# A change to a kernel

A Trainium2 kernel in raw Bass. Each change is traced through the code before it is run; then its result is given, and at the end why.

## The inputs

The reference program's inputs, by name, type and shape:

~~~text
x: float32 [4, 256, 128]
ctx_1024: float32 [4, 1601, 128]
fside_BxSxS2_0: float32 [4, 256, 1601]
mask_Bx1x1xS2_ff0: float32 [4, 1, 1, 1601]
L0_attn_Wqkv: float32 [384, 128]
L0_attn_Wo: float32 [128, 128]
L0_xattn_Wq: float32 [4, 128, 16, 64]
L0_xattn_Wk: float32 [4, 128, 16, 64]
L0_xattn_Wv: float32 [4, 128, 16, 64]
L0_xattn_Wo: float32 [4, 16, 64, 128]
L0_xattn_Wth: float32 [4, 1, 32]
L0_xattn_bth: float32 [4, 32]
L0_xattn_Wto: float32 [4, 32, 1]
L0_xattn_bto: float32 [4, 1]
L0_xattn_Wf1: float32 [4, 128, 512]
L0_xattn_bf1: float32 [4, 512]
L0_xattn_Wf2: float32 [4, 512, 128]
L0_xattn_bf2: float32 [4, 128]
L0_ffn_Wg: float32 [8, 128]
L0_ffn_W1: float32 [8, 256, 128]
L0_ffn_W2: float32 [8, 128, 256]
L0_ffn_W3: float32 [8, 256, 128]
~~~

## The kernel

This version passes the check below. Parts that the changes do not touch are left out, as marked.

~~~python
from contextlib import ExitStack
import concourse.bass as bass
from concourse import mybir
F32 = mybir.dt.float32
F32R = mybir.dt.float32r
ALU = mybir.AluOpType
ACT = mybir.ActivationFunctionType
P = 128
B, S, D, T = 4, 256, 128, 1601
FT = S // P
L, HEADS, HD, HID = 4, 16, 64, 32
STEPS = L * B
PAIRS = HEADS // 2
UNITS = HEADS * FT
TT = -(-T // P)
LAST = T - (TT - 1) * P
TE = T + T % 2
TG = 4
CUT = 1024
FILT, FB = 512, 4
SH, SHD, GH = 16, 8, 4
SG = SH // GH
E, EH, CAP = 8, 256, 128
TOK = B * S
TILES = TOK // P
BIG = 3.0e38
START = ["XN1", "Q0", "QK0"]
OPENING = [(None, "VO", "Q"), (None, "QK0"), ("PV",), ("PV",)]
MIDDLE = [("PV", "VO", "Q"), ("PV", "QK"), ("PV", "OT"), ("PV", "Y")]
FINAL = [("PV", "VO"), ("PV", "XN1"), ("PV", "OT", "Q"), ("PV", "Y", "QK")]
SECOND = [("PV", "VO", "Q", "XN2"), ("PV", "QK", "H0"), ("PV", "OT", "H1"), ("PV", "Y", "Y2", "Y3")]
def flat(kind):
    return [name for slot in kind for name in slot if name]
AHEAD = 2
PER_PAIR = len(flat(MIDDLE))
OPENED = len(START) + len(flat(OPENING)) + PER_PAIR
AT_FINAL = PER_PAIR * (PAIRS - 1 - AHEAD)
AT_FIRST = AT_FINAL + len(flat(FINAL))
AT_SECOND = AT_FIRST + PER_PAIR
TASKS = AT_SECOND + len(flat(SECOND))
assert TASKS % 2 == 0
NORMS = 2
CHAIN_SA = 3 + 4
CHAIN_STEP = 2 * 4 + 1
def task_number(s, local):
    return OPENED + s * TASKS + local
def opening(emit):
    first = len(START)
    emit(0, 0, 0, OPENING, first, first % 2, first - 1)
    second = first + len(flat(OPENING))
    emit(0, 1, 1, MIDDLE, second, second % 2, first + flat(OPENING).index("QK0"))
def turn_of(s, emit, each_j):
    def one(step, p, parity, kind, local, odd, qk_local):
        emit(step, p, parity, kind, task_number(s, local), (OPENED + odd) % 2, task_number(s, qk_local))
    qk = flat(MIDDLE).index("QK")
    with each_j(0, (PAIRS - 1 - AHEAD) // 2) as j:
        for half in range(2):
            one(s, 2 * j + AHEAD + half, half, MIDDLE, 2 * PER_PAIR * j + PER_PAIR * half, PER_PAIR * half,
                2 * PER_PAIR * j + PER_PAIR * (half - 1) + qk)
    one(s, PAIRS - 2, 0, MIDDLE, AT_FINAL - PER_PAIR, AT_FINAL - PER_PAIR, AT_FINAL - 2 * PER_PAIR + qk)
    one(s, PAIRS - 1, 1, FINAL, AT_FINAL, AT_FINAL, AT_FINAL - PER_PAIR + qk)
    one(s + 1, 0, 0, MIDDLE, AT_FIRST, AT_FIRST, AT_FINAL + flat(FINAL).index("QK"))
    one(s + 1, 1, 1, SECOND, AT_SECOND, AT_SECOND, AT_FIRST + qk)
def pair_of(name, p, parity):
    if name in ("Q", "QK", "QK0"):
        return p + 1, 1 - parity
    if name in ("OT", "Y"):
        return p - 1, 1 - parity
    return p, parity
def weights_row(s, p):
    step, pair = (s, p) if p < PAIRS else (s + 1, p - PAIRS)
    return (step // B * PAIRS + pair) % (L * PAIRS)
def build(nc, d):
    with ExitStack() as ctx:
        def sb(name, shape):
            return ctx.enter_context(nc.sbuf_tensor(name, shape, F32))
        def sem(name):
            return ctx.enter_context(nc.semaphore(name))
        psum = ctx.enter_context(nc.psum_tensor("banks", [P, 8, 512], F32))
# ... lines 80 to 84 left out
        xs = sb("xs", [P, B, FT, D])
        x_sa = sb("x_sa", [P, B, FT, D])
        dist = sb("dist", [P, 2, FT, T])
# ... lines 88 to 90 left out
        nb_cur = sb("nb_cur", [P, FT, T])
        ctxT = sb("ctxT", [P, 2, 2, TE])
        ctxT_in = sb("ctxT_in", [P, T])
        prob = sb("prob", [P, 2, T])
        probT = sb("probT", [P, 2, TT, P])
        ctxN = sb("ctxN", [P, 2, TT, P])
# ... lines 97 to 102 left out
        xcur = sb("xcur", [P, FT, D])
# ... lines 104 to 113 left out
        OT = sb("OT", [P, 4, P])
# ... lines 115 to 120 left out
        def sems(*names):
            return [sem(n) for n in names]
        (const_ld, coef_ld, x_ld, xT_ld, out_st) = sems("const_ld", "coef_ld", "x_ld", "xT_ld", "out_st")
        (dist_ld, gate_ld, sa_ri, mo_n, carried) = sems("dist_ld", "gate_ld", "sa_ri", "mo_n", "carried")
# ... lines 125 to 135 left out
         sa_pv, sa_on, sa_oT, sa_oTc, sa_y) = sems(
            "sa_qkv", "sa_rope", "sa_turned", "sa_qkT", "sa_qm", "sa_scores", "sa_scored", "sa_exp", "sa_pT",
            "sa_pTc", "sa_pv", "sa_on", "sa_oT", "sa_oTc", "sa_y")
        (mo_x, mo_xT, mo_xTc, mo_sc, mo_scc, mo_max, mo_e, mo_w, mo_wT, mo_wTc, mo_h, mo_sil, mo_g, mo_y,
         mo_acc, out_ready) = sems(
            "mo_x", "mo_xT", "mo_xTc", "mo_sc", "mo_scc", "mo_max", "mo_e", "mo_w", "mo_wT", "mo_wTc", "mo_h",
            "mo_sil", "mo_g", "mo_y", "mo_acc", "out_ready")
        flatD1 = dist[:, 1].rearrange("p a b -> p (a b)")
        cos = flatD1[:, 0:4 * D].rearrange("p (a b) -> p a b", a=FT)
        sin = flatD1[:, 4 * D:8 * D].rearrange("p (a b) -> p a b", a=FT)
        wqkvT = flatD1[:, 8 * D:11 * D]
        woT = flatD1[:, 11 * D:12 * D]
        cmask = flatD1[:, 12 * D:15 * D]
        sa_x = flatD1[:, 15 * D:17 * D].rearrange("p (a b) -> p a b", a=FT)
        sa_xT = flatD1[:, 17 * D:19 * D]
        hmask = sb("hmask", [P, SH])
        flatT = probT[:, :, :, :].rearrange("p a b c -> p (a b c)")
        flatV = ctxN[:, 0].rearrange("p a b -> p (a b)")
        qkr = flatT[:, 0:512].rearrange("p (a b) -> p a b", a=2)
        rot1 = flatT[:, 512:1024].rearrange("p (a b) -> p a b", a=2)
        rot2 = flatT[:, 1024:1536].rearrange("p (a b) -> p a b", a=2)
        v_sa = flatT[:, 1536:1792].rearrange("p (a b) -> p a b", a=2)
        qkT = flatT[:, 1792:2304].rearrange("p (a b) -> p a b", a=2)
        o_sa = flatT[:, 2304:2560].rearrange("p (a b) -> p a b", a=2)
        oT_sa = flatT[:, 2560:2816]
        qm = flatV[:, 0:1024].rearrange("p (a b) -> p a b", a=GH)
        flatP = prob[:, :, :].rearrange("p a b -> p (a b)")
        s_sa = flatP[:, 0:1536].rearrange("p (a b) -> p a b", a=GH)
        pT_sa = flatP[:, 1536:3072].rearrange("p (a b) -> p a b", a=GH)
        nm_sa = sb("nm_sa", [P, 2, GH])
        rs_sa = sb("rs_sa", [P, 2, GH])
        ri_sa = sb("ri_sa", [P, 2, GH])
        flatR = relu[:, :, :, :].rearrange("p a b c -> p (a b c)")
        flatD = dist[:, :, :, :].rearrange("p a b c -> p (a b c)")
# ... lines 170 to 185 left out
        sm8 = sb("sm8", [E, 4])
        tick = sb("tick", [P, 1])
        wT = sb("wT", [P, TILES, E])
        x_tiles = d["x"].rearrange("b (t p) d -> b p t d", p=P)
        f_tiles = d["fside"].rearrange("b (t p) k -> b p t k", p=P)
        def tiles_of(g):
            return range(4 * g, min(4 * g + 4, TT))
        def rows_of(t):
            return P if t < TT - 1 else LAST
        block = ctx.enter_context(nc.Block())
        def apart(eng):
            eng.sem_inc(carried, 1)
        @block.sync
        def _(sp):
# ... lines 200 to 202 left out
            sp.sem_inc(on_done, 4)
            sp.sem_inc(mm_copied, 2)
            sp.sem_inc(term_done, 2)
            for dst, name in ((ident[:], "ident"), (wqkvT, "wqkvT"), (woT, "woT"), (hmask[:], "hmask"),
                              (cmask, "cmask"), (cos, "cos"), (sin, "sin")):
                sp.dma_start(dst, d[name]).then_inc(const_ld, 16)
            for dst, name in ((coef[:, 0], "wth"), (coef[:, 1], "bth"), (negc[:], "wto"), (nbto[:], "bto")):
                sp.dma_start(dst, d[name].to_broadcast(dst.shape)).then_inc(coef_ld, 16)
            sp.dma_start(maskb[:], d["mask"][0].to_broadcast([P, T])).then_inc(mask_ld, 16)
            sp.dma_start(dist[:, 0], f_tiles[0]).then_inc(dist_ld, 16)
            sp.wait_ge(nmask_done, 1)
            sp.dma_start(maskb[:], d["mask"][1].to_broadcast([P, T])).then_inc(mask_ld, 16)
            with sp.Fori(0, B) as b:
                sp.dma_start(sa_xT, d["xT"][b]).then_inc(xT_ld, 16)
                sp.dma_start(sa_x, x_tiles[b]).then_inc(x_ld, 16)
                sp.wait_ge(x_written, b + 1)
                apart(sp)
            sp.wait_ge(dist_ld, 16)
            sp.dma_start(dist[:, 1], f_tiles[1]).then_inc(dist_ld, 16)
            for p in range(2):
                sp.dma_start(wpair[:, p], d["wpair"][p]).then_inc(w_ld[p], 16)
            def load_ctxT(s):
                sp.dma_start(ctxT_in[:], d["ctxT"][s % B]).then_inc(ctxT_ld, 16)
            def load_ctxN(s, parity):
                rows = d["ctx"][s % B]
                whole = (TT - 1) * P
                sp.dma_start(ctxN[:, parity, 0:TT - 1], rows[0:whole].rearrange("(t p) d -> p t d", p=P)
                             ).then_inc(ctxN_ld, 16)
                sp.dma_start(ctxN[0:LAST, parity, TT - 1], rows[whole:T]).then_inc(ctxN_ld, 16)
            def load_ffn(s):
                layer = s // B % L
                for dst, name in ((wf1, "wf1"), (wf2, "wf2"), (bf1, "bf1")):
                    sp.dma_start(dst[:], d[name][layer]).then_inc(ffn_ld, 16)
                sp.dma_start(bf2[:], d["bf2"][layer].to_broadcast([P, D])).then_inc(ffn_ld, 16)
            def load_weights(s, p, number, half):
                sp.wait_ge(mm, number + 1)
                apart(sp)
                sp.dma_start(wpair[:, half], d["wpair"][weights_row(s, p)]).then_inc(w_ld[half], 16)
            load_ctxT(0)
            load_ctxN(0, 0)
            load_ffn(0)
            sp.wait_ge(term_done, HID + 3)
            sp.dma_start(maskb[:], d["mask"][2 % B].to_broadcast([P, T])).then_inc(mask_ld, 16)
            load_weights(0, 2, len(START) + flat(OPENING).index("VO"), 0)
            load_weights(0, 3, OPENED - PER_PAIR + flat(MIDDLE).index("VO"), 1)
            with sp.Fori(0, STEPS) as s:
                starts = [PER_PAIR * i for i in range(PAIRS - AHEAD)] + [AT_FIRST, AT_SECOND]
                for i, at in enumerate(starts):
# ... lines 251 to 260 left out
                    elif i == 2:
                        sp.wait_ge(relu_done, HID * (s + 1))
                        apart(sp)
                        sp.dma_start(dist[:, s % 2], f_tiles[(s + 2) % B]).then_inc(dist_ld, 16)
                    elif at == AT_FIRST:
                        sp.wait_ge(term_done, HID * (s + 2) + 3)
                        apart(sp)
                        sp.dma_start(maskb[:], d["mask"][(s + 3) % B].to_broadcast([P, T])).then_inc(mask_ld, 16)
# ... lines 269 to 288 left out
        def _(pool):
            nc.gpsimd.memset(ctxT[:, :, :, T:TE], 0.0)
            nc.gpsimd.memset(half[:], 0.5).then_inc(half_set, 1)
            pool.wait_ge(half_set, 1)
            def root(n, width):
                pool.wait_ge(var_ready, n + 1)
                nc.gpsimd.tensor_tensor(sd[:, 0:width], vv[:, 0:width], half[:, 0:width], ALU.pow
                                        ).then_inc(std_ready, 1)
            def split_ctxT(s, parity):
                high, low = ctxT[:, parity, 0, 0:T], ctxT[:, parity, 1, 0:T]
                pool.wait_ge(ctxT_ld, 16 * (s + 1))
                nc.gpsimd.tensor_copy(high.bitcast(F32R), ctxT_in[:]).then_inc(ctxT_high, 1)
                pool.wait_ge(ctxT_high, s + 1)
                nc.gpsimd.tensor_tensor(low.bitcast(F32R), ctxT_in[:], high, ALU.subtract).then_inc(ctxT_split, 1)
            with pool.Fori(0, B) as n:
                root(n, FT)
            root(B, FT)
            split_ctxT(0, 0)
            with pool.Fori(0, STEPS) as s:
                pool.wait_ge(scores, 2 * UNITS * s + 2)
                split_ctxT(s + 1, (s + 1) % 2)
                for i in range(NORMS):
                    root(B + 1 + NORMS * s + i, FT)
            for n in range(3):
                root(B + 1 + NORMS * STEPS + n, TILES)
        @block.tensor
        def _(pe):
            mat = nc.tensor.matmul
            def turn(out, in_, k=P):
                return nc.tensor.transpose(out, in_, ident[0:k, 0:k])
            pe.wait_ge(const_ld, 16 * 7)
            with pe.Fori(0, B) as b:
                pe.wait_ge(xT_ld, 16 * (b + 1))
                for ft in range(FT):
                    mat(psum[:, 6 + ft, 0:3 * D], sa_xT[:, ft * P:(ft + 1) * P], wqkvT, start=True, stop=True
                        ).then_inc(sa_qkv, 1)
                pe.wait_ge(sa_rope, b + 1)
                for a in range(2):
                    for ft in range(FT):
                        last = turn(psum[:, 6, (2 * a + ft) * P:(2 * a + ft + 1) * P], qkr[:, ft, a * D:(a + 1) * D])
                last.then_inc(sa_turned, 1)
                with pe.Fori(0, SG) as g:
                    group = b * SG + g
                    for h in range(GH):
                        pe.wait_ge(sa_qm, GH * group + h + 1)
                        mat(psum[:, h, 0:P], qm[:, h, 0:P], qkT[:, 1, 0:P], start=True, stop=True)
                        mat(psum[:, h, P:3 * P], qm[:, h, P:2 * P], qkT[:, 1, :], start=True, stop=True
                            ).then_inc(sa_scores, 1)
                    for h in range(GH):
                        pe.wait_ge(sa_exp, GH * group + h + 1)
                        if h >= 2:
                            pe.wait_ge(sa_pTc, GH * group + h - 1)
                        for c in range(3):
                            last = turn(psum[:, 4 + h % 2, c * P:(c + 1) * P], s_sa[:, h, c * P:(c + 1) * P])
                        last.then_inc(sa_pT, 1)
                    pe.wait_ge(sa_pTc, GH * group + GH)
                    for h in range(GH):
                        vs = [v_sa[:, ft, bass.ds(g * (GH * SHD) + h * SHD, SHD)] for ft in range(FT)]
                        o = [psum[:, 7, (a * GH + h) * SHD:(a * GH + h + 1) * SHD] for a in range(2)]
                        mat(o[0], pT_sa[:, h, 0:P], vs[0], start=True, stop=True)
                        mat(o[1], pT_sa[:, h, P:2 * P], vs[0], start=True, stop=False)
                        last = mat(o[1], pT_sa[:, h, 2 * P:3 * P], vs[1], start=False, stop=True)
                    last.then_inc(sa_pv, 1)
                pe.wait_ge(sa_on, (b + 1) * SG)
                for ft in range(FT):
                    last = turn(psum[:, 6, ft * P:(ft + 1) * P], o_sa[:, ft, :])
# ... lines 355 to 357 left out
                    last = mat(psum[:, 7, ft * P:(ft + 1) * P], oT_sa[:, ft * P:(ft + 1) * P], woT,
                               start=True, stop=True)
                last.then_inc(sa_y, 1)
            def task(kind, s, n, bank, p, parity):
                ps = psum[:, bank, :]
                pe.wait_ge(mm_copied, n + (2 if kind in ("Q0", "QK0") else 1))
                if kind[0] == "X":
                    pe.wait_ge(xn_done, 1 if isinstance(s, int) else
                               NORMS * (s + 1) if kind == "XN1" else NORMS * s + 1)
                    for ft in range(FT):
                        last = turn(ps[:, ft * P:(ft + 1) * P], xn[:, ft, :])
                elif kind in ("Q", "Q0"):
                    pe.wait_ge(w_ld[parity], 16 * (s * (PAIRS // 2) + p // 2 + 1))
                    last = mat(ps[:, 0:S], wpair[:, parity, 0, :], xnT[:, 0], start=True, stop=True)
                elif kind in ("QK", "QK0"):
                    last = mat(ps, wpair[:, parity, 1, :], q_sb[:, :, :].rearrange("p h c -> p (h c)"),
                               start=True, stop=True)
                elif kind == "VO":
                    last = mat(ps[:, 0:2 * P], wpair[:, parity, 2, :],
                               wpair[:, parity, 3:5, :].rearrange("p h c -> p (h c)"), start=True, stop=True)
                elif kind == "OT":
                    pe.wait_ge(on_done, 4 + s * UNITS + 4 * (p + 1))
                    for k in range(4):
                        last = turn(ps[:, k * P:(k + 1) * P], On[:, parity, k, :])
                elif kind == "Y":
                    for ft in range(FT):
                        for h in range(2):
                            last = mat(ps[:, ft * P:(ft + 1) * P], OT[:, 2 * h + ft, :], vo[:, parity, h, :],
                                       start=(h == 0), stop=(h == 1))
                elif kind[0] == "H":
                    if kind == "H0":
                        pe.wait_ge(ffn_ld, 16 * 4 * s)
                    for i in range(2):
                        f = 2 * int(kind[1]) + i
                        last = mat(ps[:, i * S:(i + 1) * S], wf1[:, f * P:(f + 1) * P], xnT[:, 1],
                                   start=True, stop=True)
                else:
                    ft = int(kind[1]) - 2
                    for f in range(FB):
                        last = mat(ps[:, 0:P], hT[:, f, ft * P:(ft + 1) * P], wf2[:, f, :],
                                   start=(f == 0), stop=(f == FB - 1))
                last.then_inc(mm, 1)
# ... lines 400 to 413 left out
            def unit_turn(s, u, k, groups):
                n = s * UNITS + u
                for g in groups:
                    if g == 0:
                        pe.wait_ge(exped, n + 1)
                    pe.wait_ge(turn_copied, TG * n + g + 1)
                    for i, t in enumerate(tiles_of(g)):
                        m = rows_of(t)
                        last = turn(psum[0:m, 4 + g % 2, i * P:(i + 1) * P], prob[:, k % 2, t * P:t * P + m])
                    last.then_inc(turned, 1)
            def unit_pv(s, u, k, number, bank, of_step):
                n = s * UNITS + u
                pe.wait_ge(turn_copied, TG * (n + 1) + 2)
                pe.wait_ge(mm_copied, number + 1)
                for t in range(TT):
                    m = rows_of(t)
                    last = mat(psum[:, bank, 0:P], probT[0:m, k % 2, t, :], ctxN[0:m, of_step, t, :],
                               start=(t == 0), stop=(t == TT - 1))
                last.then_inc(mm, 1)
# ... lines 433 to 498 left out
        @block.scalar
        def _(act):
            fun = nc.scalar.activation
            def bias_relu(n, buf, slot, first):
                act.wait_ge(term_done, n + 1)
                fun(relu[:, buf], slot, ACT.Relu, bias=coef[:, 1, bass.ds(n, 1)],
                    scale=coef[:, 0, bass.ds(n, 1)]).then_inc(relu_done, 1)
            act.wait_ge(coef_ld, 16 * 4)
            act.wait_ge(dist_ld, 16)
            with act.Fori(0, B * SG) as group:
                for h in range(GH):
                    for a in range(2):
                        act.wait_ge(sa_scored, 2 * GH * group + 2 * h + a + 1)
                        part = s_sa[:, h, 0:P] if a == 0 else s_sa[:, h, P:3 * P]
                        last = fun(part, part, ACT.Exp, scale=-1.0, bias=nm_sa[:, a, h:h + 1],
                                   accum_out=rs_sa[:, a, h:h + 1])
                    last.then_inc(sa_exp, 1)
                for i in range(2):
                    bias_relu(2 * group + i, i, dist[:, 0], False)
                for h in range(GH):
                    act.wait_ge(sa_pT, GH * group + h + 1)
                    fun(pT_sa[:, h, :], psum[:, 4 + h % 2, 0:3 * P], ACT.Copy).then_inc(sa_pTc, 1)
            def unit_exp(s, u, k):
                n = s * UNITS + u
                act.wait_ge(scored, 2 * n + 4)
                fun(prob[:, k % 2, :], prob[:, k % 2, :], ACT.Exp, scale=-1.0, bias=nm[:, k:k + 1],
                    accum_out=rsum[:, k:k + 1]).then_inc(exped, 1)
            def unit_copy(s, u, k, groups):
                n = s * UNITS + u
                for g in groups:
                    act.wait_ge(turned, TG * (n + 2) + g + 1)
                    if g == 0:
                        act.wait_ge(on_done, n + 3)
                    ts = tiles_of(g)
                    m = rows_of(ts[-1])
                    fun(probT[0:m, k % 2, ts[0]:ts[-1] + 1, :],
                        psum[0:m, 4 + g % 2, 0:len(ts) * P].rearrange("p (t q) -> p t q", q=P), ACT.Copy
                        ).then_inc(turn_copied, 1)
            def pair(s, p, parity, kind, base, odd, qk_task):
                if isinstance(p, int) and p == 0:
                    act.wait_ge(dist_ld, 16 * (s + 2))
                for k in range(4):
                    u = 4 * p + k
                    turned_before = kind is not OPENING or k >= 1
                    bias_relu((s + 1) * HID + u, k % 2, dist[:, (s + 1) % 2], False)
                    if turned_before:
                        unit_copy(s, u - 1, (k - 1) % 4, (0, 1))
                    unit_exp(s, u, k)
                    if turned_before:
                        unit_copy(s, u - 1, (k - 1) % 4, (2, 3))
            opening(pair)
            with act.Fori(0, STEPS) as s:
                turn_of(s, pair, act.Fori)
            act.wait_ge(mo_max, 1)
            fun(ex8, sc8, ACT.Exp, bias=sm8[:, 0:1]).then_inc(mo_e, 1)
            for i in range(4 * E):
                act.wait_ge(mo_h, i + 1)
                if i >= 2:
                    act.wait_ge(mo_g, i - 1)
                fun(sil[:, i % 2, 0:512], psum[:, 2 * (i % 2), :], ACT.Silu).then_inc(mo_sil, 1)
        @block.vector
        def _(dve):
            v = nc.vector
            chain = {"base": 0, "n": 0}
            def link(ins):
                chain["n"] += 1
                ins.then_inc(dve_chain, 1)
                dve.wait_ge(dve_chain, chain["base"] + chain["n"])
            def norm(n, src, width, before, after, out, done):
                for t in range(width):
                    last = v.bn_stats(bn[:, t, :], src(t))
                link(last)
                apart(dve)
                for t in range(width):
                    last = v.bn_aggr(mv[:, t, :], bn[:, t, :])
                link(last)
                v.tensor_scalar(vv[:, 0:width], mv[:, 0:width, 1], before, None, ALU.add).then_inc(var_ready, 1)
                dve.wait_ge(std_ready, n + 1)
                link(v.tensor_scalar(rs[:, 0:width], sd[:, 0:width], after, None, ALU.add))
                link(v.reciprocal(rs[:, 0:width], rs[:, 0:width]))
                for t in range(width):
                    last = v.tensor_scalar(out(t), src(t), mv[:, t, 0:1], rs[:, t:t + 1], ALU.subtract, ALU.mult)
                last.then_inc(done, 1)
            def bias_term(n, buf, first, tiles=range(FT), out=nb_next):
                if 0 in tiles:
                    dve.wait_ge(relu_done, n + 1)
                    dve.wait_ge(term_done, n + 2)
                for ft in tiles:
                    start = maskb[:, :] if first else nb_next[:, ft, :]
                    last = v.scalar_tensor_tensor(out=out[:, ft, :], in0=relu[:, buf, ft, :],
                                                  scalar=negc[:, bass.ds(n, 1)], in1=start,
                                                  op0=ALU.mult, op1=ALU.add)
                if FT - 1 in tiles:
                    last.then_inc(term_done, 1)
# ... lines 593 to 599 left out
            last.then_inc(nmask_done, 1)
            dve.wait_ge(nmask_done, 1)
            dve.wait_ge(const_ld, 16 * 7)
            setup = chain["n"]
            with dve.Fori(0, B) as b:
                chain["base"], chain["n"] = setup + b * CHAIN_SA, 0
                dve.wait_ge(sa_qkv, FT * (b + 1))
                for ft in range(FT):
                    ps = psum[:, 6 + ft, 0:2 * D]
                    v.tensor_tensor(rot1[:, ft, :], ps, cos[:, ft, :], ALU.mult)
                    two = [x.rearrange("p (i two) -> p i two", two=2) for x in (rot2[:, ft, :], ps, sin[:, ft, :])]
                    for a in range(2):
                        last = v.tensor_tensor(two[0][:, :, a], two[1][:, :, 1 - a], two[2][:, :, a], ALU.mult)
                    v.tensor_copy(v_sa[:, ft, :], psum[:, 6 + ft, 2 * D:3 * D])
                link(last)
                v.tensor_tensor(qkr, rot1, rot2, ALU.add).then_inc(sa_rope, 1)
                dve.wait_ge(sa_turned, b + 1)
                link(v.tensor_copy(qkT, psum[:, 6, :].rearrange("p (a c) -> p a c", a=2)))
                apart(dve)
                with dve.Fori(0, SG) as g:
                    group = b * SG + g
                    for h in range(GH):
                        v.tensor_scalar(qm[:, h, :], qkT[:, 0, :], hmask[:, bass.ds(g * GH + h, 1)], None, ALU.mult
                                        ).then_inc(sa_qm, 1)
                    for h in range(GH):
                        dve.wait_ge(sa_scores, GH * group + h + 1)
                        for a, (lo, hi) in enumerate(((0, P), (P, 3 * P))):
                            apart(dve)
                            v.tensor_tensor_reduce(out=s_sa[:, h, lo:hi], in0=psum[:, h, lo:hi],
                                                   in1=cmask[:, lo:hi], scale=1.0, scalar=BIG, op0=ALU.add,
                                                   op1=ALU.min, accum_out=nm_sa[:, a, h:h + 1]).then_inc(sa_scored, 1)
                    for i in range(2):
                        bias_term(2 * group + i, i, False)
                    dve.wait_ge(sa_pv, group + 1)
                    v.reciprocal(ri_sa[:], rs_sa[:]).then_inc(sa_ri, 1)
                    dve.wait_ge(sa_ri, group + 1)
                    v.tensor_tensor(o_sa[:, :, bass.ds(g * GH * SHD, GH * SHD)].rearrange("p a (h c) -> p a h c", c=SHD),
                                    psum[:, 7, 0:2 * GH * SHD].rearrange("p (a h c) -> p a h c", a=2, c=SHD),
                                    ri_sa[:].rearrange("p a (h o) -> p a h o", o=1).to_broadcast([P, 2, GH, SHD]),
                                    ALU.mult).then_inc(sa_on, 1)
                dve.wait_ge(sa_oT, b + 1)
                v.tensor_copy(oT_sa, psum[:, 6, 0:S]).then_inc(sa_oTc, 1)
                dve.wait_ge(sa_y, b + 1)
                dve.wait_ge(x_ld, 16 * (b + 1))
                link(v.tensor_tensor(xcur[:], sa_x, psum[:, 7, 0:S].rearrange("p (a c) -> p a c", a=2), ALU.add))
                norm(b, lambda t: xcur[:, t, :], FT, 1e-5, 0.0, lambda t: xs[:, b, t, :], x_written)
                chain_sa = chain["n"]
            assert chain_sa == CHAIN_SA, chain_sa
            after_sa = setup + B * CHAIN_SA
            def copy(kind, s, n, bank, p, parity):
                ps = psum[:, bank, :]
                dve.wait_ge(mm, n + 1)
                if kind[0] == "X":
                    last = v.tensor_copy(xnT[:, int(kind == "XN2")], ps[:, 0:S])
                elif kind in ("Q", "Q0"):
                    for h in range(2):
                        k = slice(h * HD, (h + 1) * HD)
                        last = v.tensor_scalar(q_sb[k, h, :], ps[k, 0:S], -float(HD) ** -0.5, None, ALU.mult)
                elif kind in ("QK", "QK0"):
                    high, low = (qk_sb[:, parity, i].rearrange("p h c -> p (h c)") for i in range(2))
                    v.tensor_copy(high.bitcast(F32R), ps).then_inc(qk_high, 1)
                    dve.wait_ge(qk_high, s * PAIRS + p + 1)
                    last = v.tensor_tensor(low.bitcast(F32R), ps, high, ALU.subtract)
                elif kind == "VO":
                    last = v.tensor_copy(vo[:, parity], ps[:, 0:2 * P].rearrange("p (h c) -> p h c", h=2))
                elif kind == "OT":
                    last = v.tensor_copy(OT[:], ps.rearrange("p (k c) -> p k c", k=4))
                elif kind == "Y":
                    before = xs[:, s % B] if isinstance(p, int) and p == 0 else xcur[:]
                    last = v.tensor_tensor(xcur[:], before, ps[:, 0:S].rearrange("p (a c) -> p a c", a=2), ALU.add)
                elif kind in ("Y2", "Y3"):
                    ft = int(kind[1]) - 2
                    last = v.tensor_tensor(xs[:, (s + B - 1) % B, ft], xmid[:, ft], ps[:, 0:P], ALU.add)
                elif kind[0] == "H":
                    for i in range(2):
                        f = 2 * int(kind[1]) + i
                        last = v.tensor_scalar(hT[:, f, :], ps[:, i * S:(i + 1) * S], bf1[:, f:f + 1], 0.0,
                                               ALU.add, ALU.max)
                last.then_inc(mm_copied, 1)
                if kind == "Y3":
                    v.memset(tick[:], 0.0).then_inc(x_written, 1)
            def unit_add(s, u, k):
                n = s * UNITS + u
                dve.wait_ge(turned, TG * (n + 1))
                for c, (lo, hi) in enumerate(((0, CUT), (CUT, T))):
# ... lines 685 to 688 left out
                    v.tensor_tensor_reduce(
                        out=prob[:, k % 2, lo:hi],
                        in0=psum[:, 2 * c:2 * c + 2, :].rearrange("p a b -> p (a b)")[:, 0:hi - lo],
                        in1=nb_cur[:, k % 2, lo:hi], scale=1.0, scalar=BIG if c == 0 else nmA[:, k:k + 1],
                        op0=ALU.add, op1=ALU.min, accum_out=(nmA if c == 0 else nm)[:, k:k + 1]).then_inc(scored, 1)
            def unit_norm(s, u, k, number, bank, parity):
                n = s * UNITS + u
                dve.wait_ge(mm, number + 1)
                v.reciprocal(rinv[:, k:k + 1], rsum[:, k:k + 1]).then_inc(rinv_done, 1)
                dve.wait_ge(rinv_done, n + 1)
                v.tensor_scalar(On[:, parity, k, :], psum[:, bank, 0:P], rinv[:, k:k + 1], None, ALU.mult
                                ).then_inc(mm_copied, 1)
                v.memset(tick[:], 0.0).then_inc(on_done, 1)
            def negate_mask(s):
                dve.wait_ge(term_done, HID * s + 2)
                dve.wait_ge(mask_ld, 16 * (s + 1))
                v.tensor_scalar(maskb[:], maskb[:], -1.0, nbto[:, bass.ds(s, 1)], ALU.mult, ALU.add
                                ).then_inc(nmask_done, 1)
                dve.wait_ge(nmask_done, s + 1)
# ... lines 708 to 783 left out
            def gate(i):
                hh, c = i // 2 % 2, i % 2
                dve.wait_ge(mo_sil, i + 1)
                if i >= 4 and i % 4 == 0:
                    dve.wait_ge(mo_y, 2 * (i // 4))
                v.tensor_tensor(gat[:, hh, c * 512:(c + 1) * 512], sil[:, i % 2, 0:512],
                                psum[:, 2 * (i % 2) + 1, :], ALU.mult).then_inc(mo_g, 1)
# ... lines 791 to 808 left out
def kernel(**inputs):
# ... lines 810 to 812 left out
    def f(name):
        return np.ascontiguousarray(inputs[name])
# ... lines 815 to 828 left out
    sign = np.tile(np.array([-1.0, 1.0], np.float32), SHD // 2)
    wide = lambda a: np.tile(a.astype(np.float32), (1, 2 * SH)).reshape(FT, P, 2 * D).transpose(1, 0, 2)
    upper = np.where(np.arange(P)[None, :] > np.arange(P)[:, None], 1e30, 0.0).astype(np.float32)
    cmask = np.concatenate([upper, np.zeros((P, P), np.float32), upper], axis=1)
    hmask = np.where(np.arange(P)[:, None] // SHD == np.arange(SH)[None, :], -float(SHD) ** -0.5, 0.0)
# ... lines 834 to 851 left out
    d = {n: nc.dram_tensor("in_" + n, a.shape, F32, kind="ExternalInput").ap() for n, a in arrays.items()}
    d["out"] = nc.dram_tensor("out", (B, S, D), F32, kind="ExternalOutput").ap()
# ... lines 854 to 856 left out
~~~

## The check

Each version is built for the chip and then run in the instruction-level simulator with its race detector on. The run must end, and the outputs must be finite and agree with the reference within bounds. A version can fail by a data race, a semaphore race, a deadlock, NaN or inf, wrong values, a read of memory that it has not written, or a refusal by the build. The simulator fills memory that was never written with NaN and refuses most reads of bytes that still belong to an earlier tile. The race detector takes semaphore waits and drains, with what follows from them, as order. Queue order serves between TensorE's matmuls and transposes, except in the row-tile case below; on another engine it does not order a compute instruction's write after an earlier compute instruction's read, whatever the distance. It also counts as data races, when nothing orders them, two engines on one PSUM bank and 32-partition quadrant, reads included; two matmuls from different row tiles of one tiling mode into one bank and quadrant; and two Pool instructions in which different Q7 cores both read or both write the same 16 partitions, the cores being counted from each operand's start partition. A wait on an engine's compute instruction covers its earlier compute instructions. Most reads of SBUF or PSUM bytes last written under another tensor's name are refused, padding included.

## Change 1, to the kernel above

~~~diff
--- before.py
+++ after.py
@@ -39,6 +39,7 @@
 AT_SECOND = AT_FIRST + PER_PAIR
 TASKS = AT_SECOND + len(flat(SECOND))
 assert TASKS % 2 == 0
+FIRST_BATCH = 0
 NORMS = 2
 CHAIN_SA = 3 + 4
 CHAIN_STEP = 2 * 4 + 1
@@ -136,6 +137,7 @@
          sa_pv, sa_on, sa_oT, sa_oTc, sa_y) = sems(
             "sa_qkv", "sa_rope", "sa_turned", "sa_qkT", "sa_qm", "sa_scores", "sa_scored", "sa_exp", "sa_pT",
             "sa_pTc", "sa_pv", "sa_on", "sa_oT", "sa_oTc", "sa_y")
+        sa_added = sem("sa_added")
         (mo_x, mo_xT, mo_xTc, mo_sc, mo_scc, mo_max, mo_e, mo_w, mo_wT, mo_wTc, mo_h, mo_sil, mo_g, mo_y,
          mo_acc, out_ready) = sems(
             "mo_x", "mo_xT", "mo_xTc", "mo_sc", "mo_scc", "mo_max", "mo_e", "mo_w", "mo_wT", "mo_wTc", "mo_h",
@@ -146,24 +148,22 @@
         wqkvT = flatD1[:, 8 * D:11 * D]
         woT = flatD1[:, 11 * D:12 * D]
         cmask = flatD1[:, 12 * D:15 * D]
-        sa_x = flatD1[:, 15 * D:17 * D].rearrange("p (a b) -> p a b", a=FT)
-        sa_xT = flatD1[:, 17 * D:19 * D]
+        sa_xT = flatD1[:, 15 * D:17 * D]
         hmask = sb("hmask", [P, SH])
         flatT = probT[:, :, :, :].rearrange("p a b c -> p (a b c)")
-        flatV = ctxN[:, 0].rearrange("p a b -> p (a b)")
+        flatV = ctxN[:, :, :, :].rearrange("p i a b -> p (i a b)")
         qkr = flatT[:, 0:512].rearrange("p (a b) -> p a b", a=2)
         rot1 = flatT[:, 512:1024].rearrange("p (a b) -> p a b", a=2)
         rot2 = flatT[:, 1024:1536].rearrange("p (a b) -> p a b", a=2)
-        v_sa = flatT[:, 1536:1792].rearrange("p (a b) -> p a b", a=2)
-        qkT = flatT[:, 1792:2304].rearrange("p (a b) -> p a b", a=2)
-        o_sa = flatT[:, 2304:2560].rearrange("p (a b) -> p a b", a=2)
-        oT_sa = flatT[:, 2560:2816]
-        qm = flatV[:, 0:1024].rearrange("p (a b) -> p a b", a=GH)
-        flatP = prob[:, :, :].rearrange("p a b -> p (a b)")
-        s_sa = flatP[:, 0:1536].rearrange("p (a b) -> p a b", a=GH)
-        pT_sa = flatP[:, 1536:3072].rearrange("p (a b) -> p a b", a=GH)
-        nm_sa = sb("nm_sa", [P, 2, GH])
-        rs_sa = sb("rs_sa", [P, 2, GH])
+        qkT = flatT[:, 1536:2048].rearrange("p (a b) -> p a b", a=2)
+        o_sa = flatT[:, 2048:2304].rearrange("p (a b) -> p a b", a=2)
+        oT_sa = flatT[:, 2304:2560]
+        v_sa = flatT[:, 2560:3072].rearrange("p (i a b) -> p i a b", i=2, a=FT)
+        qm = flatV[:, 0:2048].rearrange("p (i a b) -> p i a b", i=2, a=GH)
+        s_sa = prob[:, :, 0:1536].rearrange("p i (a b) -> p i a b", a=GH)
+        pT_sa = nb_cur[:, 0, 0:1536].rearrange("p (a b) -> p a b", a=GH)
+        nm_sa = sb("nm_sa", [P, 2, 2, GH])
+        rs_sa = sb("rs_sa", [P, 2, 2, GH])
         ri_sa = sb("ri_sa", [P, 2, GH])
         flatR = relu[:, :, :, :].rearrange("p a b c -> p (a b c)")
         flatD = dist[:, :, :, :].rearrange("p a b c -> p (a b c)")
@@ -186,7 +186,7 @@
         sm8 = sb("sm8", [E, 4])
         tick = sb("tick", [P, 1])
         wT = sb("wT", [P, TILES, E])
-        x_tiles = d["x"].rearrange("b (t p) d -> b p t d", p=P)
+        x_tiles = d["x"].rearrange("b (t p) d -> p b t d", p=P)
         f_tiles = d["fside"].rearrange("b (t p) k -> b p t k", p=P)
         def tiles_of(g):
             return range(4 * g, min(4 * g + 4, TT))
@@ -203,20 +203,22 @@
             sp.sem_inc(on_done, 4)
             sp.sem_inc(mm_copied, 2)
             sp.sem_inc(term_done, 2)
+            sp.sem_inc(sa_added, 1)
             for dst, name in ((ident[:], "ident"), (wqkvT, "wqkvT"), (woT, "woT"), (hmask[:], "hmask"),
                               (cmask, "cmask"), (cos, "cos"), (sin, "sin")):
                 sp.dma_start(dst, d[name]).then_inc(const_ld, 16)
             for dst, name in ((coef[:, 0], "wth"), (coef[:, 1], "bth"), (negc[:], "wto"), (nbto[:], "bto")):
                 sp.dma_start(dst, d[name].to_broadcast(dst.shape)).then_inc(coef_ld, 16)
+            sp.dma_start(xs[:], x_tiles).then_inc(x_ld, 16)
             sp.dma_start(maskb[:], d["mask"][0].to_broadcast([P, T])).then_inc(mask_ld, 16)
             sp.dma_start(dist[:, 0], f_tiles[0]).then_inc(dist_ld, 16)
             sp.wait_ge(nmask_done, 1)
             sp.dma_start(maskb[:], d["mask"][1].to_broadcast([P, T])).then_inc(mask_ld, 16)
-            with sp.Fori(0, B) as b:
+            for b in range(B):
+                if b >= 1:
+                    sp.wait_ge(sa_qkv, FT * b)
                 sp.dma_start(sa_xT, d["xT"][b]).then_inc(xT_ld, 16)
-                sp.dma_start(sa_x, x_tiles[b]).then_inc(x_ld, 16)
-                sp.wait_ge(x_written, b + 1)
-                apart(sp)
+            sp.wait_ge(x_written, B)
             sp.wait_ge(dist_ld, 16)
             sp.dma_start(dist[:, 1], f_tiles[1]).then_inc(dist_ld, 16)
             for p in range(2):
@@ -317,38 +319,56 @@
             def turn(out, in_, k=P):
                 return nc.tensor.transpose(out, in_, ident[0:k, 0:k])
             pe.wait_ge(const_ld, 16 * 7)
-            with pe.Fori(0, B) as b:
+            def sa_project(b):
                 pe.wait_ge(xT_ld, 16 * (b + 1))
+                if b is not FIRST_BATCH:
+                    pe.wait_ge(sa_scored, 2 * GH * SG * b)
                 for ft in range(FT):
-                    mat(psum[:, 6 + ft, 0:3 * D], sa_xT[:, ft * P:(ft + 1) * P], wqkvT, start=True, stop=True
+                    mat(psum[:, ft, 0:3 * D], sa_xT[:, ft * P:(ft + 1) * P], wqkvT, start=True, stop=True
                         ).then_inc(sa_qkv, 1)
+            def sa_turn(b):
                 pe.wait_ge(sa_rope, b + 1)
                 for a in range(2):
                     for ft in range(FT):
-                        last = turn(psum[:, 6, (2 * a + ft) * P:(2 * a + ft + 1) * P], qkr[:, ft, a * D:(a + 1) * D])
+                        last = turn(psum[:, 2, (2 * a + ft) * P:(2 * a + ft + 1) * P], qkr[:, ft, a * D:(a + 1) * D])
                 last.then_inc(sa_turned, 1)
-                with pe.Fori(0, SG) as g:
-                    group = b * SG + g
-                    for h in range(GH):
-                        pe.wait_ge(sa_qm, GH * group + h + 1)
-                        mat(psum[:, h, 0:P], qm[:, h, 0:P], qkT[:, 1, 0:P], start=True, stop=True)
-                        mat(psum[:, h, P:3 * P], qm[:, h, P:2 * P], qkT[:, 1, :], start=True, stop=True
-                            ).then_inc(sa_scores, 1)
-                    for h in range(GH):
-                        pe.wait_ge(sa_exp, GH * group + h + 1)
-                        if h >= 2:
-                            pe.wait_ge(sa_pTc, GH * group + h - 1)
-                        for c in range(3):
-                            last = turn(psum[:, 4 + h % 2, c * P:(c + 1) * P], s_sa[:, h, c * P:(c + 1) * P])
-                        last.then_inc(sa_pT, 1)
-                    pe.wait_ge(sa_pTc, GH * group + GH)
-                    for h in range(GH):
-                        vs = [v_sa[:, ft, bass.ds(g * (GH * SHD) + h * SHD, SHD)] for ft in range(FT)]
-                        o = [psum[:, 7, (a * GH + h) * SHD:(a * GH + h + 1) * SHD] for a in range(2)]
-                        mat(o[0], pT_sa[:, h, 0:P], vs[0], start=True, stop=True)
-                        mat(o[1], pT_sa[:, h, P:2 * P], vs[0], start=True, stop=False)
-                        last = mat(o[1], pT_sa[:, h, 2 * P:3 * P], vs[1], start=False, stop=True)
-                    last.then_inc(sa_pv, 1)
+            def sa_head_scores(b, g):
+                for h in range(GH):
+                    pe.wait_ge(sa_qm, GH * (b * SG + g) + h + 1)
+                    mat(psum[:, h, 0:P], qm[:, g % 2, h, 0:P], qkT[:, 1, 0:P], start=True, stop=True)
+                    mat(psum[:, h, P:3 * P], qm[:, g % 2, h, P:2 * P], qkT[:, 1, :], start=True, stop=True
+                        ).then_inc(sa_scores, 1)
+            def sa_outputs(b, g):
+                group = b * SG + g
+                for h in range(GH):
+                    pe.wait_ge(sa_exp, GH * group + h + 1)
+                    if h >= 2:
+                        pe.wait_ge(sa_pTc, GH * group + h - 1)
+                    for c in range(3):
+                        last = turn(psum[:, 4 + h % 2, c * P:(c + 1) * P], s_sa[:, g % 2, h, c * P:(c + 1) * P])
+                    last.then_inc(sa_pT, 1)
+                pe.wait_ge(sa_pTc, GH * group + GH)
+                if g == 0:
+                    pe.wait_ge(sa_added, b + 1)
+                else:
+                    pe.wait_ge(sa_on, group)
+                for h in range(GH):
+                    vs = [v_sa[:, b % 2, ft, (g * GH + h) * SHD:(g * GH + h + 1) * SHD] for ft in range(FT)]
+                    o = [psum[:, 7, (a * GH + h) * SHD:(a * GH + h + 1) * SHD] for a in range(2)]
+                    mat(o[0], pT_sa[:, h, 0:P], vs[0], start=True, stop=True)
+                    mat(o[1], pT_sa[:, h, P:2 * P], vs[0], start=True, stop=False)
+                    last = mat(o[1], pT_sa[:, h, 2 * P:3 * P], vs[1], start=False, stop=True)
+                last.then_inc(sa_pv, 1)
+            def sa_batch(b, more):
+                for g in range(SG):
+                    if g < SG - 1:
+                        sa_head_scores(b, g + 1)
+                    elif more:
+                        sa_project(b + 1)
+                    sa_outputs(b, g)
+                if more:
+                    sa_turn(b + 1)
+                    sa_head_scores(b + 1, 0)
                 pe.wait_ge(sa_on, (b + 1) * SG)
                 for ft in range(FT):
                     last = turn(psum[:, 6, ft * P:(ft + 1) * P], o_sa[:, ft, :])
@@ -358,6 +378,12 @@
                     last = mat(psum[:, 7, ft * P:(ft + 1) * P], oT_sa[:, ft * P:(ft + 1) * P], woT,
                                start=True, stop=True)
                 last.then_inc(sa_y, 1)
+            sa_project(FIRST_BATCH)
+            sa_turn(FIRST_BATCH)
+            sa_head_scores(FIRST_BATCH, 0)
+            with pe.Fori(0, B - 1) as b:
+                sa_batch(b, True)
+            sa_batch(B - 1, False)
             def task(kind, s, n, bank, p, parity):
                 ps = psum[:, bank, :]
                 pe.wait_ge(mm_copied, n + (2 if kind in ("Q0", "QK0") else 1))
@@ -499,25 +525,36 @@
         @block.scalar
         def _(act):
             fun = nc.scalar.activation
-            def bias_relu(n, buf, slot, first):
+            def bias_relu(n, buf, slot):
                 act.wait_ge(term_done, n + 1)
                 fun(relu[:, buf], slot, ACT.Relu, bias=coef[:, 1, bass.ds(n, 1)],
                     scale=coef[:, 0, bass.ds(n, 1)]).then_inc(relu_done, 1)
             act.wait_ge(coef_ld, 16 * 4)
             act.wait_ge(dist_ld, 16)
-            with act.Fori(0, B * SG) as group:
+            def sa_exps(b, g):
                 for h in range(GH):
                     for a in range(2):
-                        act.wait_ge(sa_scored, 2 * GH * group + 2 * h + a + 1)
-                        part = s_sa[:, h, 0:P] if a == 0 else s_sa[:, h, P:3 * P]
-                        last = fun(part, part, ACT.Exp, scale=-1.0, bias=nm_sa[:, a, h:h + 1],
-                                   accum_out=rs_sa[:, a, h:h + 1])
+                        act.wait_ge(sa_scored, 2 * GH * (b * SG + g) + 2 * h + a + 1)
+                        part = s_sa[:, g % 2, h, 0:P] if a == 0 else s_sa[:, g % 2, h, P:3 * P]
+                        last = fun(part, part, ACT.Exp, scale=-1.0, bias=nm_sa[:, g % 2, a, h:h + 1],
+                                   accum_out=rs_sa[:, g % 2, a, h:h + 1])
                     last.then_inc(sa_exp, 1)
-                for i in range(2):
-                    bias_relu(2 * group + i, i, dist[:, 0], False)
-                for h in range(GH):
-                    act.wait_ge(sa_pT, GH * group + h + 1)
-                    fun(pT_sa[:, h, :], psum[:, 4 + h % 2, 0:3 * P], ACT.Copy).then_inc(sa_pTc, 1)
+            def sa_batch(b, more):
+                for g in range(SG):
+                    group = b * SG + g
+                    if g < SG - 1:
+                        sa_exps(b, g + 1)
+                    for h in range(GH):
+                        act.wait_ge(sa_pT, GH * group + h + 1)
+                        fun(pT_sa[:, h, :], psum[:, 4 + h % 2, 0:3 * P], ACT.Copy).then_inc(sa_pTc, 1)
+                    if g == SG - 1 and more:
+                        sa_exps(b + 1, 0)
+                    for i in range(2):
+                        bias_relu(2 * group + i, i, dist[:, 0])
+            sa_exps(FIRST_BATCH, 0)
+            with act.Fori(0, B - 1) as b:
+                sa_batch(b, True)
+            sa_batch(B - 1, False)
             def unit_exp(s, u, k):
                 n = s * UNITS + u
                 act.wait_ge(scored, 2 * n + 4)
@@ -540,7 +577,7 @@
                 for k in range(4):
                     u = 4 * p + k
                     turned_before = kind is not OPENING or k >= 1
-                    bias_relu((s + 1) * HID + u, k % 2, dist[:, (s + 1) % 2], False)
+                    bias_relu((s + 1) * HID + u, k % 2, dist[:, (s + 1) % 2])
                     if turned_before:
                         unit_copy(s, u - 1, (k - 1) % 4, (0, 1))
                     unit_exp(s, u, k)
@@ -600,52 +637,75 @@
             last.then_inc(nmask_done, 1)
             dve.wait_ge(nmask_done, 1)
             dve.wait_ge(const_ld, 16 * 7)
-            setup = chain["n"]
-            with dve.Fori(0, B) as b:
-                chain["base"], chain["n"] = setup + b * CHAIN_SA, 0
+            def sa_rotate(b):
                 dve.wait_ge(sa_qkv, FT * (b + 1))
                 for ft in range(FT):
-                    ps = psum[:, 6 + ft, 0:2 * D]
+                    ps = psum[:, ft, 0:2 * D]
                     v.tensor_tensor(rot1[:, ft, :], ps, cos[:, ft, :], ALU.mult)
                     two = [x.rearrange("p (i two) -> p i two", two=2) for x in (rot2[:, ft, :], ps, sin[:, ft, :])]
                     for a in range(2):
                         last = v.tensor_tensor(two[0][:, :, a], two[1][:, :, 1 - a], two[2][:, :, a], ALU.mult)
-                    v.tensor_copy(v_sa[:, ft, :], psum[:, 6 + ft, 2 * D:3 * D])
+                    v.tensor_copy(v_sa[:, b % 2, ft, :], psum[:, ft, 2 * D:3 * D])
                 link(last)
                 v.tensor_tensor(qkr, rot1, rot2, ALU.add).then_inc(sa_rope, 1)
+            def sa_mask_queries(g):
+                for h in range(GH):
+                    v.tensor_scalar(qm[:, g % 2, h, :], qkT[:, 0, :], hmask[:, g * GH + h:g * GH + h + 1], None,
+                                    ALU.mult).then_inc(sa_qm, 1)
+            def sa_mask_scores(b, g):
+                for h in range(GH):
+                    dve.wait_ge(sa_scores, GH * (b * SG + g) + h + 1)
+                    for a, (lo, hi) in enumerate(((0, P), (P, 3 * P))):
+                        apart(dve)
+                        v.tensor_tensor_reduce(out=s_sa[:, g % 2, h, lo:hi], in0=psum[:, h, lo:hi],
+                                               in1=cmask[:, lo:hi], scale=1.0, scalar=BIG, op0=ALU.add,
+                                               op1=ALU.min, accum_out=nm_sa[:, g % 2, a, h:h + 1]
+                                               ).then_inc(sa_scored, 1)
+            def sa_first_group(b):
                 dve.wait_ge(sa_turned, b + 1)
-                link(v.tensor_copy(qkT, psum[:, 6, :].rearrange("p (a c) -> p a c", a=2)))
-                apart(dve)
-                with dve.Fori(0, SG) as g:
+                link(v.tensor_copy(qkT, psum[:, 2, :].rearrange("p (a c) -> p a c", a=2)))
+                sa_mask_queries(0)
+                sa_mask_scores(b, 0)
+                sa_mask_queries(1)
+            def sa_batch(b, more):
+                chain["base"], chain["n"] = after_front + b * CHAIN_SA, 0
+                for g in range(SG):
                     group = b * SG + g
-                    for h in range(GH):
-                        v.tensor_scalar(qm[:, h, :], qkT[:, 0, :], hmask[:, bass.ds(g * GH + h, 1)], None, ALU.mult
-                                        ).then_inc(sa_qm, 1)
-                    for h in range(GH):
-                        dve.wait_ge(sa_scores, GH * group + h + 1)
-                        for a, (lo, hi) in enumerate(((0, P), (P, 3 * P))):
-                            apart(dve)
-                            v.tensor_tensor_reduce(out=s_sa[:, h, lo:hi], in0=psum[:, h, lo:hi],
-                                                   in1=cmask[:, lo:hi], scale=1.0, scalar=BIG, op0=ALU.add,
-                                                   op1=ALU.min, accum_out=nm_sa[:, a, h:h + 1]).then_inc(sa_scored, 1)
-                    for i in range(2):
-                        bias_term(2 * group + i, i, False)
+                    if g < SG - 1:
+                        sa_mask_scores(b, g + 1)
+                        if g < SG - 2:
+                            sa_mask_queries(g + 2)
+                    elif more:
+                        sa_rotate(b + 1)
+                    bias_term(2 * group, 0, False)
+                    if g < SG - 1:
+                        bias_term(2 * group + 1, 1, False)
                     dve.wait_ge(sa_pv, group + 1)
-                    v.reciprocal(ri_sa[:], rs_sa[:]).then_inc(sa_ri, 1)
+                    v.reciprocal(ri_sa[:], rs_sa[:, g % 2]).then_inc(sa_ri, 1)
                     dve.wait_ge(sa_ri, group + 1)
-                    v.tensor_tensor(o_sa[:, :, bass.ds(g * GH * SHD, GH * SHD)].rearrange("p a (h c) -> p a h c", c=SHD),
+                    v.tensor_tensor(o_sa[:, :, g * GH * SHD:(g + 1) * GH * SHD].rearrange("p a (h c) -> p a h c", c=SHD),
                                     psum[:, 7, 0:2 * GH * SHD].rearrange("p (a h c) -> p a h c", a=2, c=SHD),
                                     ri_sa[:].rearrange("p a (h o) -> p a h o", o=1).to_broadcast([P, 2, GH, SHD]),
                                     ALU.mult).then_inc(sa_on, 1)
+                if more:
+                    sa_first_group(b + 1)
                 dve.wait_ge(sa_oT, b + 1)
                 v.tensor_copy(oT_sa, psum[:, 6, 0:S]).then_inc(sa_oTc, 1)
+                bias_term(2 * (b + 1) * SG - 1, 1, False)
                 dve.wait_ge(sa_y, b + 1)
-                dve.wait_ge(x_ld, 16 * (b + 1))
-                link(v.tensor_tensor(xcur[:], sa_x, psum[:, 7, 0:S].rearrange("p (a c) -> p a c", a=2), ALU.add))
+                dve.wait_ge(x_ld, 16)
+                link(v.tensor_tensor(xcur[:], xs[:, b], psum[:, 7, 0:S].rearrange("p (a c) -> p a c", a=2), ALU.add))
+                v.memset(tick[:], 0.0).then_inc(sa_added, 1)
                 norm(b, lambda t: xcur[:, t, :], FT, 1e-5, 0.0, lambda t: xs[:, b, t, :], x_written)
+            sa_rotate(FIRST_BATCH)
+            sa_first_group(FIRST_BATCH)
+            after_front = chain["n"]
+            with dve.Fori(0, B - 1) as b:
+                sa_batch(b, True)
                 chain_sa = chain["n"]
             assert chain_sa == CHAIN_SA, chain_sa
-            after_sa = setup + B * CHAIN_SA
+            sa_batch(B - 1, False)
+            after_sa = chain["base"] + chain["n"]
             def copy(kind, s, n, bank, p, parity):
                 ps = psum[:, bank, :]
                 dve.wait_ge(mm, n + 1)
~~~

### Trace

1. The diff, hunk by hunk.
- Constant `FIRST_BATCH = 0`; new semaphore `sa_added`.
- Views: `sa_x` goes and `sa_xT` moves to 15D:17D. `v_sa`, `qm`, `s_sa`, `nm_sa`, `rs_sa` get two buffers, and `pT_sa` moves into `nb_cur`.
- SP: `sa_added` starts at 1, one load of `xs`, and a static loop for `xT` gated by `sa_qkv`.
- PE: projection goes to banks 0 and 1, the q/k turn to bank 2. Scores run one group ahead, with new waits on `sa_scored`, `sa_on`, `sa_added`.
- ACT: `sa_exps` runs one group ahead. `bias_relu` loses an unused argument.
- DVE: split into `sa_rotate`, `sa_mask_queries`, `sa_mask_scores`, `sa_first_group`, `sa_batch`. The last bias term of each batch moves behind the oT copy.

2. View bounds. `probT` holds 2*13*128 = 3328 words per partition and `v_sa` ends at 3072. `ctxN` also holds 3328 and `qm` ends at 2048. `s_sa` takes 1536 of 1601 in each half of `prob`, and `pT_sa` takes 1536 of 1601 in `nb_cur[:, 0]`. `load_ctxN(0, 0)` is issued after `sp.wait_ge(x_written, B)`. The views fit.

3. Can an `xT` load overwrite a projection's operand? Load b waits for `sa_qkv` at FT*b: 2, 4, 6. Each value means both matmuls of batch b-1 have completed. The one `xs` load is awaited by `dve.wait_ge(x_ld, 16)` before `xs[:, b]` is read, and the norm's write of `xs[:, b]` comes later. Closed.

4. Banks 0 to 3. `sa_project(b + 1)` waits `sa_scored` >= 32*(b+1), which covers all four groups of batch b, so the DVE reads of banks 0 to 3 are over. The first projection skips the wait because its argument is the object `FIRST_BATCH`. Scores of group g+1 wait on `sa_qm`. DVE issues those queries after `sa_mask_scores` of group g, so the wait covers the bank reads. Scores of group 0 follow queries issued after the rotation and the `qkT` copy, covering banks 0, 1 and 2.

5. Banks 4, 5 and 7. Turn h >= 2 waits for copy h-2, and the pv matmuls wait for all four copies. For g >= 1, `pe.wait_ge(sa_on, group)` covers the DVE read of bank 7. For g = 0, `sa_added` >= b+1 is needed: batch 0 meets the initial 1. DVE's first increment follows `sa_y` 1, which PE raises after that wait, so no second increment can meet it. Closed.

6. Double buffers. `qm[:, 0]` is rewritten for group 2 after `sa_mask_scores(b, 1)` has waited on PE's later matmuls. `s_sa` for g+1 is rewritten after the `sa_pv` wait of group g-1. `ri_sa` is rewritten after an `sa_pv` wait, behind which PE has waited on `sa_on` or `sa_added`. `pT_sa` is rewritten by ACT after a turn that PE issued behind the previous pv matmuls, and the check takes a wait on an engine's compute instruction as covering its earlier compute instructions. These are ordered.

7. Chain count. One rotation link, one `qkT` link, one `xcur` link and four in `norm` give 7, equal to `CHAIN_SA`. The two front links are in `after_front`. The last batch has 5, and `after_sa` uses `chain["n"]` directly. Closed.

8. Progress of the first trips, b = 0. ACT's front `sa_exps(0, 0)` meets `sa_scored` 1 to 8. At g = 0 DVE masks group 1 (`sa_scored` to 16), then `bias_term(0)` needs `relu_done` >= 1. ACT runs exps of group 1, the copies of group 0, then `bias_relu` 0 and 1. PE meanwhile issues scores 1 and outputs 0. Both engines move on. Groups 1 and 2 go the same way: after g = 2, `relu_done` is 6, terms 0 to 5 are done, and `sa_scored` is 32.

9. Now g = 3 of b = 0, where `more` is true. DVE executes `elif more: sa_rotate(b + 1)`. PE's `sa_project(1)` needs `sa_scored` >= 32 and `xT_ld` >= 32, both reachable, so the rotation completes. DVE then runs `bias_term(2 * group, 0, False)` with group = 3, n = 6. Its line `dve.wait_ge(relu_done, n + 1)` needs 7.

10. Who raises `relu_done` to 7? Only `bias_relu(6, ...)` on ACT. ACT at g = 3 performs the four copies of group 3, which PE's outputs allow. Then comes `if g == SG - 1 and more: sa_exps(b + 1, 0)`, ahead of `for i in range(2): bias_relu(2 * group + i, i, dist[:, 0])`. The first wait in `sa_exps(1, 0)` is `sa_scored` >= 8*4 + 1 = 33.

11. Who raises `sa_scored` to 33? Only `sa_mask_scores(1, 0)`, inside `sa_first_group(1)`. DVE reaches that call after the whole g loop, hence after `bias_term(6)`. So DVE waits for ACT's relu 6, and ACT waits for DVE's score 33. Each wait stands in front of the other's producer on an in-order queue.

12. Could a hidden increment break the cycle? SP's lines 200 to 202 are left out. The printed uses speak for `relu_done` starting at 0: `bias_relu(n)` is the n-th increment, term n reads its result after `n + 1`, and SP takes `HID * (s + 1)` as the end of a whole step's relus. A head start would let term n read `relu` before it is written, in the passing code also. Deferring the second term does not help, because the first term, 6, is the one that blocks. The Fori body with `more=True` covers b = 0, 1, 2, so the cycle is met on the first trip.

13. Does PE offer another way out? PE finishes `sa_outputs(0, 3)` and `sa_turn(1)`, then waits in `sa_head_scores(1, 0)` for `sa_qm` 17, which DVE also issues only in `sa_first_group(1)`. PE stops too, and SP stays at `x_written`.

14. Weighing. The bank, buffer and chain changes traced close with named waits, and no race shows before the fourth group of batch 0. The cycle between `relu_done` >= 7 on DVE and `sa_scored` >= 33 on ACT does not depend on timing. The forecast is a deadlock in the self-attention part at b = 0, g = 3.

Verdict before the run: it deadlocks (chance of passing: 3 in 100).

### Result

The version deadlocked.

~~~text
DeadlockException: Deadlock detected!
simulate(): machine quiescent with 16 timeline(s) still parked — deadlock:
  Core 0: DVE waits for ACT, ACT waits for DVE.
  The program has branches, so an instruction said to be still to come may never run.
  Core 0: DVE is stuck at I-6265 (RegisterAlu, just before kernel.py:625): relu_done (Sem140) is 6 and must be >= 7. ACT I-4285 (Activation, kernel.py:530) adds 1 on each pass of its loop, and ACT is stuck in that loop at I-4495; 47 more instructions would add to it.
  Core 0: ACT is stuck at I-4495 (Activation, kernel.py:539): sa_scored (Sem148) is 32 and must be >= 33. DVE I-8858 (ISA, kernel.py:660) adds 1 on each pass of its loop, and DVE is stuck in that loop at I-6265; 55 more instructions would add to it.
  Core 0: PL is stuck at I-344 (TensorTensor, kernel.py:297): var_ready (Sem127) is 0 and must be >= 1. DVE I-6366 (TensorScalarPtr, kernel.py:612) would add 1, but comes 63 instructions after I-6265, where DVE is stuck; 7 more ins
~~~

## Trying a fix

Steps 9 to 11 found this fault. DVE, holding `relu_done` 6, needs 7 for term 6; ACT, holding `sa_scored` 32, needs 33 in `sa_exps(1, 0)`, placed ahead of relu 6. The repair must issue relu 6 before those exps. The Pool wait on `var_ready`, in the cut message, follows from DVE's stop.

~~~diff
--- before.py
+++ after.py
@@ -548,8 +548,8 @@
                         act.wait_ge(sa_pT, GH * group + h + 1)
                         fun(pT_sa[:, h, :], psum[:, 4 + h % 2, 0:3 * P], ACT.Copy).then_inc(sa_pTc, 1)
+                    for i in range(2):
+                        bias_relu(2 * group + i, i, dist[:, 0])
                     if g == SG - 1 and more:
                         sa_exps(b + 1, 0)
-                    for i in range(2):
-                        bias_relu(2 * group + i, i, dist[:, 0])
             sa_exps(FIRST_BATCH, 0)
             with act.Fori(0, B - 1) as b:
~~~

Relus 6 and 7 need `term_done` 7 and 8, which the initial 2 and terms 0 to 5 supply. Term 6 then runs, and DVE reaches `sa_first_group(1)`. Relu 8 stays behind exps of the next batch's group 1, whose scores DVE masks after term 7, so buffers and counts keep their order. Later batches repeat this, and the last has no next exps. A race or a left-out use of the moved views could still show. Chance of passing: 85 in 100.

The patched version passed the check.

The run confirms the forecast: the cycle is gone and no other fault shows in the check, though the patched version was not run on a chip. The patch cures the fault. It gives up starting the next batch's first exps ahead of the relus, for relu 7 too, which could have stayed behind them. "The repair must issue relu 6 before those exps" is too strong: by the code, deferring DVE's term 6 behind `sa_first_group` would also break the cycle, though this was not tried.

## Why change 1 failed

The rule comes from the code and the message: two in-order streams stop for good when each one's wait stands in front of the other's producer. Before the change ACT took a group's exps and then its relus, and DVE masked that group's scores before its terms, so both met in the same order. The Trainium skill's PSUM page calls the ScalarE and VectorE queues strict FIFO, so a chip would hang too, though this was not run there.

The trace in hindsight. The forecast was right, with the true cause. Steps 9 to 11 decided it.

Step 13 is false in "SP stays at `x_written`". Before its fourth `xT` load SP waits for `sa_qkv` >= FT·3 = 6, and only two projections have run, giving 4, so SP parks there.

Step 7 leaves out the base in "`after_sa` uses `chain["n"]` directly". The line is `chain["base"] + chain["n"]`, with base `after_front` + 21 for the last batch. The counts 7 and 5 recount correctly.

Step 12 rested partly on left-out lines for a `relu_done` head start. The reported value, equal to the number of relus issued, settles that there is none.

To carry over. When a change moves one engine's work for the next iteration ahead of its remaining work in this one, list what the partner engine still needs from that remaining work before it produces the input for the moved part, and do this at the loop boundary as well as for a middle trip.
